# A change to a kernel

A Trainium2 kernel in raw Bass. Each change is traced through the code before it is run; then its result is given, and at the end why.

## The inputs

From the reference program:

~~~python
kernel_name = 'mk_seq_preln_d1_jaxref_r4_56402a'
_drawn_inputs = setup_inputs
def setup_inputs(seed: int=0):
    np.random.seed(seed)
    _w = jnp.asarray
    def _L0_attn_setup():
        import jax, jax.numpy as jnp
        import numpy as np
        EMBED_DIM = 512
        NUM_HEADS = 32
        HEAD_DIM = EMBED_DIM // NUM_HEADS
        BATCH = 2
        SEQ_LEN = 512
        key = jax.random.key(seed)
        ks = jax.random.split(key, 5)
        scale = 1.0 / np.sqrt(EMBED_DIM)
        x = jax.random.normal(ks[0], (BATCH, SEQ_LEN, EMBED_DIM), dtype=jnp.float32)
        Wq = jax.random.normal(ks[1], (EMBED_DIM, EMBED_DIM), dtype=jnp.float32) * scale
        Wk = jax.random.normal(ks[2], (EMBED_DIM, EMBED_DIM), dtype=jnp.float32) * scale
        Wv = jax.random.normal(ks[3], (EMBED_DIM, EMBED_DIM), dtype=jnp.float32) * scale
        Wo = jax.random.normal(ks[4], (EMBED_DIM, EMBED_DIM), dtype=jnp.float32) * scale
        return {'x': x, 'Wq': Wq, 'Wk': Wk, 'Wv': Wv, 'Wo': Wo}
    _L0_attn_in = _L0_attn_setup()
    def _L0_ffn_setup():
        import jax, jax.numpy as jnp
        import numpy as np
        HIDDEN = 512
        INTER = 1376
        LUT_SIZE = 16
        def _ghost_linear(x, idx, lut):
            w = lut[idx]
            return jnp.einsum('bsh,oh->bso', x, w)
        key = jax.random.key(seed)
        k_x, k_lut, k_g, k_u, k_d = jax.random.split(key, 5)
        x = jax.random.normal(k_x, (2, 1024, HIDDEN), dtype=jnp.float32)
        lut = jax.random.normal(k_lut, (LUT_SIZE,), dtype=jnp.float32) * 0.02
        gate_idx = jax.random.randint(k_g, (INTER, HIDDEN), 0, LUT_SIZE, dtype=jnp.int32)
        up_idx = jax.random.randint(k_u, (INTER, HIDDEN), 0, LUT_SIZE, dtype=jnp.int32)
        down_idx = jax.random.randint(k_d, (HIDDEN, INTER), 0, LUT_SIZE, dtype=jnp.int32)
        return {'x': x, 'lut': lut, 'gate_idx': gate_idx, 'up_idx': up_idx, 'down_idx': down_idx}
    _L0_ffn_in = _L0_ffn_setup()
    _d = {'L0_attn_x': _L0_attn_in['x'], 'L0_attn_Wq': _L0_attn_in['Wq'], 'L0_attn_Wk': _L0_attn_in['Wk'], 'L0_attn_Wv': _L0_attn_in['Wv'], 'L0_attn_Wo': _L0_attn_in['Wo'], 'L0_ffn_lut': _L0_ffn_in['lut'], 'L0_ffn_gate_idx': _L0_ffn_in['gate_idx'], 'L0_ffn_up_idx': _L0_ffn_in['up_idx'], 'L0_ffn_down_idx': _L0_ffn_in['down_idx']}
    _x0 = _d['L0_attn_x']
    _d['L0_attn_x'] = jax.random.normal(jax.random.fold_in(jax.random.key(seed), 1), (2, 2048, 512), dtype=_x0.dtype)
    del _x0
    return _d
def setup_inputs(seed=0):
    import zlib
    import numpy as np
    out = dict(_drawn_inputs(seed))
    spreads = {}
    factors = {}
    for name, (base, spread) in spreads.items():
        noise = np.random.default_rng([zlib.crc32(name.encode()), seed]).standard_normal(out[name].shape)
        drawn = base * np.exp(spread * noise) if base else spread * noise
        out[name] = jnp.asarray(drawn.astype(out[name].dtype))
    for name, factor in factors.items():
        out[name] = (out[name] * factor).astype(out[name].dtype)
    return out
~~~

## The kernel

This version passes the check below. Parts that the changes do not touch are left out, as marked.

~~~python
from contextlib import ExitStack
import concourse.bass as bass
from concourse import mybir
from concourse.alu_op_type import AluOpType as ALU
ACT = mybir.ActivationFunctionType
AX_X = mybir.AxisListType.X
F32 = mybir.dt.float32
# ... lines 8 to 14 stand in the diff
NEWTON = 3
KIB = 1024
def preln_attention_ghost_ffn(nc, x_in, wq_in, wk_in, wv_in, wo_in, lut_in, gate_in, up_in, down_in, out):
    B, S, D = x_in.shape
    I = gate_in.shape[0]
    LUT = lut_in.shape[0]
    K = D // P
    T = 4
    BT = T * P
    NG = B * S // BT
    GB = S // BT
    C = -(-I // P)
    HALF = LUT // 2
    SCALE = 1.0 / float((D // 32) ** 0.5)
# ... lines 29 to 36 stand in the diff
    ctx = ExitStack()
    with ctx:
        base = 16512
        def at(name, kib, shape, dt):
            return nc.alloc_sbuf_tensor_at(name, shape, dt, offset=base + int(kib * KIB))
        def sem(name):
# ... lines 43 to 49 stand in the diff
        m_lo = at("m_lo", 156, [P, K, D], F32R)
        x1 = [at("x1a", 164, [P, T, D], F32), at("x1b", 188, [P, T, D], F32)]
        h_hi = [at(f"h_hi{i}", 172 + 4 * i, [P, BT], F32R) for i in range(2)]
# ... lines 53 to 57 left out
        xn = at("xn", 196, [P, T, D], F32)
        xn_first = at("xn_first", 172, [P, T, D], F32)
        mat_x = [(at(f"mat_x_hi{b}", 60 + 32 * b, [P, K, D], F32R), at(f"mat_x_lo{b}", 68 + 32 * b, [P, K, D], F32R)) for b in range(B)]
        mat_y = [(at(f"mat_y_hi{b}", 76 + 32 * b, [P, K, D], F32R), at(f"mat_y_lo{b}", 84 + 32 * b, [P, K, D], F32R)) for b in range(B)]
        wa = (at("wa_hi", 132, [P, K, D], F32R), at("wa_lo", 140, [P, K, D], F32R))
        wb = (at("wb_hi", 164, [P, K, D], F32R), at("wb_lo", 124, [P, K, D], F32R))
        raw = [at(f"raw{i}", 184 + 2 * i, [P, D], F32) for i in range(2)]
        full = [at(f"full{i}", 178 + 2 * i, [P, D], F32) for i in range(2)]
        xg = [at(f"xg{i}", 76 + 8 * i, [P, T, D], F32) for i in range(2)]
        xg_hi = [at(f"xg_hi{i}", 108 + 4 * i, [P, D], F32R) for i in range(4)]
        xg_lo = [at(f"xg_lo{i}", 110 + 4 * i, [P, D], F32R) for i in range(4)]
# ... lines 69 to 78 stand in the diff
        lut_x = at("lut_x", 204.8125, [P, HALF], I32)
        bn = at("bn", 204.875, [P, T, 6], F32)
        mv = at("mv", 205, [P, T, 2], F32)
# ... lines 82 to 84 left out
        shift = [at(f"shift{i}", 205.3125 + i / 16, [P, T], F32) for i in range(2)]
        smax = at("smax", 205.4375, [P, 2 * K], F32)
        sbias = at("sbias", 205.5, [P, 2 * K], F32)
# ... lines 88 to 93 stand in the diff
        dve_steps = sem("dve_steps")
        idx_loaded = [sem(f"idx_loaded{i}") for i in range(2)]
# ... lines 96 to 101 stand in the diff
        xg_loaded = [sem(f"xg_loaded{i}") for i in range(2)]
        xg_stats = sem("xg_stats")
# ... lines 104 to 110 left out
        product_done = sem("product_done")
        product_taken = sem("product_taken")
        product_hi = sem("product_hi")
        product_lo = sem("product_lo")
# ... lines 115 to 119 left out
        m_stored = sem("m_stored")
# ... lines 121 to 143 left out
        GRAM, PROD, SCORE, TURN_V, MIX, FOLD = "gram", "prod", "score", "turn_v", "mix", "fold"
        groups = [(GRAM, 0), (GRAM, 1), (PROD, 0), (PROD, 1), (SCORE, 0), (SCORE, 1),
                  (TURN_V, 0), (MIX, 0), (MIX, 1), (FOLD, 0), (FOLD, 1)]
        number = {g: q for q, g in enumerate(groups)}
        LAST_ITEM = K * len(groups)
        WK, WQ, WO, WV = range(4)
        raws = [wk_in, wq_in, wo_in, wv_in]
        split_into = {WK: wa, WQ: wb, WO: wa}
        def product_bank(n):
            return bank[4 * (n // K % 2) + n % K]
        def result_of(n):
            (name, b), m = groups[n // K], n % K
# ... lines 156 to 182 stand in the diff
            if is_score(n):
                if is_score(n - 1):
                    timeline.append(("norm", n - 1))
                if not is_score(n + 1):
# ... lines 187 to 209 stand in the diff
                fixed = isinstance(j, int)
                self.n = 2 * j + off
                self.first = fixed and self.n == 0
                self.last = fixed and self.n == NG - 1
                self.parity = off % 2
                self.half = j + off // 2
            def next(self):
                return None if self.last else Block(self.j, self.off + 1)
# ... lines 218 to 240 left out
        def _(sp):
            def load_idx(u):
                c, kind = u // 3, u % 3
                if u >= 2:
                    sp.wait_ge(idx_cast, u - 1)
                n = rows(c)
                if kind < 2:
                    src = (gate_in, up_in)[kind][c * P:c * P + n, :]
                    sp.dma_start(idx_raw[u % 2][0:n, :], src).then_inc(idx_loaded[u % 2], 16)
                else:
# ... lines 251 to 256 stand in the diff
                    sp.wait_ge(product_done, K * number[(TURN_V, 0)] + r - K * WV - 1)
                elif r >= 2:
                    sp.wait_ge(raw_lo_done, r - 1)
# ... lines 260 to 282 stand in the diff
            def load_x(b):
                sp.dma_start(x1[b.parity][:], xb_dram[b.n]).then_inc(x_loaded[b.parity], 16)
            def store(b):
                sp.wait_ge(y_added, b.count(T, T - 1))
                sp.dma_start(ob_dram[b.n], x1[b.parity][:]).then_inc(out_stored[b.parity], 16)
            def reload_x(b):
                sp.wait_ge(out_stored[b.parity], 16 * b.half)
                load_x(b)
            def load_m(b):
                sp.wait_ge(attn_done, T * b.n)
# ... lines 293 to 300 stand in the diff
            store(Block(0, 0))
            reload_x(Block(0, 2))
            with sp.Fori(0, (NG - 4) // 2) as j:
# ... lines 304 to 308 left out
            load_m(Block(0, NG - 2))
            store(Block(0, NG - 3))
            reload_x(Block(0, NG - 1))
            store(Block(0, NG - 2))
            store(Block(0, NG - 1))
            for i in range(2):
                sp.wait_ge(out_stored[i], 16 * (NG // 2))
        @blk.gpsimd
        def _(pool):
# ... lines 318 to 323 stand in the diff
                                   pattern=[[-1, P]], channel_multiplier=1).then_inc(const_made, 1)
            def low(out_, whole, high):
                return pool.tensor_tensor(out_, whole, high.bitcast(F32), ALU.subtract)
            def weight_low(u):
                c, kind = u // 3, u % 3
# ... lines 329 to 337 stand in the diff
                        low(xg_lo[i % 4][:], xg_n[i % 4][:], xg_hi[i % 4][:]).then_inc(xg_lo_done, 1)
                if stage == "raw":
# ... lines 340 to 342 left out
                    hi, lo = split_into[w]
                    low(lo[:, k, :], raw[r % 2][:], hi[:, k, :]).then_inc(raw_lo_done, 1)
                if (stage == "take" and not is_score(arg)) or stage == "norm":
                    hi, lo = result_of(arg)
# ... lines 347 to 354 stand in the diff
                    pool.wait_ge(h_hi_done, b.count(C, c))
                    low(h_lo[c % 2][0:n, :], h_full[0:n, :], h_hi[c % 2][0:n, :]).then_inc(h_lo_done, 1)
                    if b.first:
                        for u in late_units(c):
                            weight_low(u)
            ffn(Block(0, 0))
# ... lines 361 to 374 stand in the diff
                elif step == "x2":
                    x2_high(Block(0, 0))
                else:
                    x_high(Block(0, 0), step)
# ... lines 379 to 384 left out
            def x_high(b, t):
                act.wait_ge(xt_turned, b.count(T, t))
                if not (b.first and t == 0):
                    act.wait_ge(attn_done, b.count(T, t - 1))
                else:
# ... lines 390 to 395 stand in the diff
            for stage, arg in timeline:
# ... lines 397 to 422 stand in the diff
                    def high(i):
                        act.wait_ge(xg_normed, i + 1)
                        if i >= 4:
                            act.wait_ge(xg_used, i - 3)
                        act.copy(xg_hi[i % 4][:], xg_n[i % 4][:]).then_inc(xg_hi_done, 1)
# ... lines 428 to 436 left out
                if stage == "raw":
# ... lines 438 to 440 left out
                    if w == WO:
                        act.wait_ge(product_done, K * (number[(PROD, 1)] + 1))
                    act.copy(split_into[w][0][:, k, :], raw[r % 2][:]).then_inc(raw_hi_done, 1)
                if stage == "take":
                    n = arg
                    hi, _ = result_of(n)
                    act.wait_ge(product_done, n + 1)
                    if n >= 2:
                        act.wait_ge(product_lo, n - 1)
                    if is_score(n):
                        s = n - K * number[(SCORE, 0)]
                        act.wait_ge(smax_done, s + 1)
                        act.mul(sbias[:, s:s + 1], smax[:, s:s + 1], -SCALE).then_inc(sbias_done, 1)
                        act.wait_ge(sbias_done, s + 1)
# ... lines 455 to 470 stand in the diff
                for c in range(C):
                    n = rows(c)
                    act.wait_ge(gate_done, b.count(C, c))
                    if not (b.first and c == 0):
                        act.wait_ge(h_done, b.count(C, c - 1))
                    act.activation(h_gate[0:n, :], bank[4][0:n, :], ACT.Silu).then_inc(silu_done, 1)
                    act.wait_ge(h_done, b.count(C, c))
                    if b.first and c == 0:
                        act.wait_ge(x2_turned, K)
                    if c >= 2:
                        act.wait_ge(down_done, b.count(C, c - 2))
                    elif not b.first:
                        act.wait_ge(down_done, b.count(C, -1))
                    act.copy(h_hi[c % 2][0:n, :], h_full[0:n, :]).then_inc(h_hi_done, 1)
# ... lines 485 to 487 left out
                    for step in preparation(b, c):
# ... lines 489 to 491 left out
                        elif step == "ln2":
                            act.wait_ge(xt_turned, b.next().count(T, T - 1))
# ... lines 494 to 496 left out
                if not b.last:
                    x2_high(b.next())
# ... lines 499 to 501 left out
        def _(pe):
            def products(out_, terms):
                last = None
                for i, ((lh, ll), (rh, rl)) in enumerate(terms):
                    for j, (a, b) in enumerate(((lh, rh), (ll, rh), (lh, rl))):
                        last = pe.matmul(out_, a, b, start=(i == 0 and j == 0), stop=(i == len(terms) - 1 and j == 2))
                return last
# ... lines 509 to 515 stand in the diff
                    pe.wait_ge(xt_lo_done, b.count(T, t - 1))
                for k in range(K):
                    last = pe.transpose(bank[6][:, k * P:(k + 1) * P], source[:, t, k * P:(k + 1) * P], ident[:])
# ... lines 519 to 524 stand in the diff
                    pe.wait_ge(m_loaded, 32 * b.half)
                products(bank[7][:], [((xt_hi[:, k, :], xt_lo[:, k, :]), (m_hi[:, k, :], m_lo[:, k, :]))
                                      for k in range(K)]).then_inc(attn_done, 1)
            def turn_x2(b, source, k):
# ... lines 529 to 532 left out
                for t in range(T):
                    last = pe.transpose(bank[6 + k % 2][:, t * P:(t + 1) * P], source[:, t, k * P:(k + 1) * P], ident[:])
                last.then_inc(x2_turned, 1)
            operands = {PROD: (mat_x, wa), SCORE: (wb, mat_y), MIX: (mat_x, wa), FOLD: (wb, mat_y)}
            before = {PROD: GRAM, SCORE: PROD, MIX: SCORE, FOLD: MIX}
            weight = {PROD: WK, SCORE: WQ, MIX: WO}
            pe.wait_ge(const_made, 4)
            for stage, arg in timeline:
                if stage == "idx":
                    u, c, kind = arg, arg // 3, arg % 3
                    n = rows(c)
# ... lines 544 to 552 stand in the diff
                        else:
                            last = pe.transpose(turned[0:n, k * P:(k + 1) * P], idx_bf[u % 2][:, k * P:k * P + n], ident_bf[:])
                    last.then_inc(idx_turned, 1)
# ... lines 556 to 571 stand in the diff
                            pe.wait_ge(product_done, K * (batch + 1))
# ... lines 573 to 581 stand in the diff
                        pe.wait_ge(raw_loaded[r % 2], 16 * (r // 2 + 1))
                        for k in range(K):
                            last = pe.transpose(product_bank(n)[:, k * P:(k + 1) * P], raw[r % 2][:, k * P:(k + 1) * P], ident[:])
                        last.then_inc(product_done, 1)
                        continue
                    left, right = operands[name]
                    left = left[b] if name in (PROD, MIX) else left
                    right = right if name in (PROD, MIX) else right[b]
                    pe.wait_ge(product_lo, K * (number[(before[name], b)] + 1))
                    if name in weight:
                        pe.wait_ge(raw_lo_done, K * (weight[name] + 1))
                    else:
                        pe.wait_ge(product_lo, K * (number[(TURN_V, 0)] + 1))
                    products(product_bank(n)[:], [([a[:, k, m * P:(m + 1) * P] for a in left], [a[:, k, :] for a in right])
                                                  for k in range(K)]).then_inc(product_done, 1)
# ... lines 597 to 603 left out
            def ffn(b):
                def down(c):
                    n = rows(c)
                    pe.wait_ge(h_lo_done, b.count(C, c))
                    if c == 0 and not b.first:
                        pe.wait_ge(y_added, b.count(T, -1))
                    if b.first:
                        pe.wait_ge(w_lo_done, 3 * c + 3)
                    for t in range(T):
                        tokens = slice(t * P, (t + 1) * P)
                        hi, lo = h_hi[c % 2][0:n, tokens], h_lo[c % 2][0:n, tokens]
                        w = w_hi[c][0:n, 2, :], w_lo[c][0:n, 2, :]
                        for j, (a, x) in enumerate(((hi, w[0]), (lo, w[0]), (hi, w[1]))):
                            last = pe.matmul(bank[t][:], a, x, start=(c == 0 and j == 0), stop=(c == C - 1 and j == 2))
                    last.then_inc(down_done, 1)
                for c in range(C):
# ... lines 620 to 622 left out
                    for kind, done, read in ((0, gate_done, silu_done), (1, up_done, h_done)):
                        if b.first:
                            pe.wait_ge(w_lo_done, 3 * c + kind + 1)
                        if not (b.first and c == 0):
                            pe.wait_ge(read, b.count(C, c - 1))
# ... lines 628 to 647 left out
        def _(dve):
            class Steps:
                base, n = 0, 0
            def step(ins):
                Steps.n += 1
                ins.then_inc(dve_steps, 1)
                return Steps.base + Steps.n
            def need(value):
                dve.wait_ge(dve_steps, value)
            def norm_stats(x, which, done):
                for t in range(T):
                    last = dve.bn_stats(bn[:, t, :], x[:, t, :])
                need(step(last))
                dve.memset(tmp[:], 0.0)
                for t in range(T):
                    last = dve.bn_aggr(mv[:, t, :], bn[:, t, :])
# ... lines 664 to 667 left out
                for _ in range(NEWTON):
                    need(step(dve.tensor_tensor(tmp[:], y[:], y[:], ALU.mult)))
                    need(step(dve.scalar_tensor_tensor(out=tmp[:], in0=tmp[:], scalar=-0.5, in1=var[:], op0=ALU.mult, op1=ALU.mult)))
                    need(step(dve.scalar_tensor_tensor(out=y[:], in0=tmp[:], scalar=1.5, in1=y[:], op0=ALU.add, op1=ALU.mult)))
                dve.scalar_tensor_tensor(out=shift[which][:], in0=mv[:, :, 0], scalar=-1.0, in1=y[:], op0=ALU.mult,
                                         op1=ALU.mult).then_inc(done, 1)
            STEPS_PER_NORM = 4 + 3 * NEWTON
            def leaf(tile, j, used=None):
                if used is not None:
                    need(used)
                return step(dve.tensor_scalar(tile[:].bitcast(I32), high_mask[:], lut_x[:, j:j + 1], lut[:, j:j + 1].bitcast(I32),
                                              ALU.bitwise_and, ALU.bitwise_xor))
# ... lines 680 to 718 stand in the diff
                                  xt_hi[:].rearrange("p k s -> p (k s)").bitcast(F32), ALU.subtract).then_inc(xt_lo_done, 1)
            def add_attention(b, t):
                dve.wait_ge(attn_done, b.count(T, t))
                dve.wait_ge(ln1_done, b.count(T, t))
                dve.tensor_tensor(x1[b.parity][:, t, :], bank[7][:], x1[b.parity][:, t, :], ALU.add).then_inc(x1_done, 1)
            def x2_low(b):
                for k in range(K):
                    dve.wait_ge(x2_hi_done, b.count(K, k))
                    dve.tensor_tensor(x2t_lo[:, k, :], bank[6 + k % 2][:], x2t_hi[:, k, :].bitcast(F32),
                                      ALU.subtract).then_inc(x2_lo_done, 1)
            def stats1(b):
                dve.wait_ge(x_loaded[b.parity], 16 * (b.half + 1))
                if not b.first:
                    dve.wait_ge(ln1_done, b.count(T, -1))
                norm_stats(x1[b.parity], 0, ln1_stats)
            def stats2(b):
                dve.wait_ge(x1_done, b.count(T, T - 1))
                if not b.first:
# ... lines 737 to 746 stand in the diff
                    if g >= 2:
                        dve.wait_ge(xg_normed, T * (g - 1))
                    norm_stats(xg[g % 2], g % 2, xg_stats)
                if stage == "take" and is_score(arg):
                    s = arg - K * number[(SCORE, 0)]
                    dve.wait_ge(product_done, arg + 1)
                    dve.reduce_max(smax[:, s:s + 1], product_bank(arg)[:], AX_X).then_inc(smax_done, 1)
                if stage == "norm":
# ... lines 755 to 762 stand in the diff
                        stats1(first)
                    elif arg == "ln2":
                        stats2(first)
                    elif arg == "x2":
                        x2_low(first)
                    else:
                        x_low(first, arg)
                        add_attention(first, arg)
            def ffn(b):
                for c in range(C):
                    n = rows(c)
                    dve.wait_ge(up_done, b.count(C, c))
                    dve.wait_ge(silu_done, b.count(C, c))
                    if not (b.first and c == 0):
                        dve.wait_ge(h_lo_done, b.count(C, c - 1))
# ... lines 778 to 785 stand in the diff
                        elif s == "stats2":
                            stats2(b.next())
                        elif s[0] == "turn":
                            x_low(b.next(), s[1])
                        elif s[0] == "attend":
                            add_attention(b.next(), s[1])
                if not b.last:
                    x2_low(b.next())
                dve.wait_ge(down_done, b.count(C, C - 1))
                for t in range(T):
                    dve.tensor_tensor(x1[b.parity][:, t, :], bank[t][:], x1[b.parity][:, t, :], ALU.add).then_inc(y_added, 1)
            ffn(first)
            begun, pairs = Steps.n, (NG - 2) // 2
# ... lines 799 to 808 left out
def kernel(**inputs):
# ... lines 810 to 815 left out
    for name, arg in zip(_INS, _ARGS):
        a = _np.ascontiguousarray(inputs[name])
        arrays[f"in_{name}"] = a
        args[arg] = nc.dram_tensor(f"in_{name}", a.shape, _mybir.dt.from_np(a.dtype), kind="ExternalInput").ap()
# ... lines 820 to 824 left out
~~~

## The check

Each version is built for the chip and then run in the instruction-level simulator with its race detector on. The run must end, and the outputs must be finite and agree with the reference within bounds. A version can fail by a data race, a semaphore race, a deadlock, NaN or inf, wrong values, a read of memory that it has not written, or a refusal by the build. The simulator fills memory that was never written with NaN and refuses most reads of bytes that still belong to an earlier tile.

## Change 1, to the kernel above

~~~diff
--- before.py
+++ after.py
@@ -8,7 +8,7 @@
 F32R = mybir.dt.float32r
 BF16 = mybir.dt.bfloat16
 I32 = mybir.dt.int32
-I16 = mybir.dt.int16
+U8 = mybir.dt.uint8
 P = 128
 EPS = 1e-5
 RSQRT_SEED = float(0x5F3759DF)
@@ -29,8 +29,8 @@
     def rows(c):
         return min(P, I - c * P)
     U = 3 * C
-    U_IDX_EARLY = 15
     U_EARLY = 21
+    LOOKS_GRAM, LOOKS_CHAIN = 8, 6
     assert (D, K, C, NG, GB, LUT) == (512, 4, 11, 8, 4, 16)
     xb_dram = x_in.rearrange("b s d -> (b s) d").rearrange("(n p t) d -> n p t d", p=P, t=T)
     ob_dram = out.rearrange("b s d -> (b s) d").rearrange("(n p t) d -> n p t d", p=P, t=T)
@@ -43,7 +43,6 @@
             return ctx.enter_context(nc.semaphore(name))
         w_hi = [at(f"w_hi{c}", 12 * c, [P, 3, D], F32R) for c in range(C)]
         w_lo = [at(f"w_lo{c}", 12 * c + 6, [P, 3, D], F32R) for c in range(C)]
-        idx_t = [at(f"idx_t{c}", 12 * c + 9, [P, 3, D], I16) for c in range(C)]
         x2t_hi = at("x2t_hi", 132, [P, K, BT], F32R)
         x2t_lo = at("x2t_lo", 140, [P, K, BT], F32R)
         m_hi = at("m_hi", 148, [P, K, D], F32R)
@@ -69,10 +68,12 @@
         xg_n = [at(f"xg_n{i}", 148 + 2 * i, [P, D], F32) for i in range(4)]
         idx_raw = [at(f"idx_raw{i}", 172 + 2 * i, [P, D], I32) for i in range(2)]
         idx_bf = [at(f"idx_bf{i}", 176 + 1 * i, [P, D], BF16) for i in range(2)]
+        idx_out = [at(f"idx_out{i}", 182 + i / 2, [P, D], U8) for i in range(4)]
         picked = [at("picked0", 188, [P, D], F32), at("picked1", 190, [P, D], F32)]
         part = [at(f"part{i}", kib, [P, D], F32) for i, kib in enumerate((192, 194, 196, 205.75))]
         high_mask = at("high_mask", 198, [P, D], I32)
-        bit_mask = [at(f"bit_mask{i}", 200 + i, [P, D], I16) for i in range(3)]
+        bit_mask = [at(f"bit_mask{i}", 200 + i / 2, [P, D], U8) for i in range(3)]
+        idx_in = [at(f"idx_in{i}", 201.5 + i / 2, [P, D], U8) for i in range(4)]
         ident = at("ident", 204, [P, P], F32)
         ident_bf = at("ident_bf", 204.5, [P, P], BF16)
         lut = at("lut", 204.75, [P, LUT], F32)
@@ -88,6 +89,7 @@
         ssum = at("ssum", 205.5625, [P, 2 * K], F32)
         srec = at("srec", 205.625, [P, 2 * K], F32)
         bank = [ctx.enter_context(nc.psum_tensor(f"bank{i}", [P, D], F32)) for i in range(8)]
+        idx_dram = nc.dram_tensor("idx_scratch", (U, P, D), U8).ap()
         m_dram = nc.dram_tensor("m_scratch", (B, 2, P, K * D), F32).ap()
         const_made = sem("const_made")
         lut_loaded = sem("lut_loaded")
@@ -96,6 +98,11 @@
         idx_cast = sem("idx_cast")
         idx_turned = sem("idx_turned")
         idx_laid = sem("idx_laid")
+        idx_stored = [sem(f"idx_stored{i}") for i in range(4)]
+        idx_back = [sem(f"idx_back{i}") for i in range(4)]
+        idx_cleared = sem("idx_cleared")
+        mirrored = sem("mirrored")
+        mirror_taken = sem("mirror_taken")
         picked_done = sem("picked_done")
         w_hi_done = sem("w_hi_done")
         w_lo_done = sem("w_lo_done")
@@ -156,27 +163,49 @@
             if name == TURN_V:
                 return [a[:, :, m * P:(m + 1) * P] for a in wb]
             pair = {GRAM: mat_x[b], SCORE: mat_x[b], PROD: mat_y[b], MIX: mat_y[b],
-                    FOLD: (m_hi, m_lo) if b == 0 else mat_x[1]}[name]
-            return [a[:, m, :] for a in pair]
+                    FOLD: (m_hi, m_lo) if b == 0 else wa}[name]
+            first = gram_first(m) if name == GRAM else 0
+            return [a[:, m, first:] for a in pair]
         def as_result(n, tile):
-            return tile[:].rearrange("p (k d) -> p k d", k=K) if groups[n // K][0] == TURN_V else tile[:]
+            name, m = groups[n // K][0], n % K
+            if name == TURN_V:
+                return tile[:].rearrange("p (k d) -> p k d", k=K)
+            return tile[:, gram_first(m):] if name == GRAM else tile[:]
+        def gram_first(m):
+            return P * min(m, K - 2)
         def is_score(n):
             return groups[n // K][0] == SCORE
+        OPS = 19
         timeline = []
-        quarters = iter([(u, q) for u in range(U_IDX_EARLY) for q in range(4)])
-        def build(n):
-            timeline.extend(("build", x) for _, x in zip(range(n), quarters))
+        looked = [0]
+        def look(n, limit):
+            for _ in range(min(n, OPS * limit - looked[0])):
+                timeline.append(("look", looked[0]))
+                looked[0] += 1
+                if looked[0] % OPS == 0:
+                    timeline.append(("built", looked[0] // OPS - 1))
+        def room(n):
+            return 15 if n < K * (number[(MIX, 0)] + 1) else 18 if n < K * (number[(FOLD, 0)] + 1) else 21
+        idx_per_block = [5, 4, 4, 5, 0, 5, 5, 5]
+        assert sum(idx_per_block) == U
+        U_HIGH_BANKS = sum(idx_per_block[0:GB])
+        U_BEFORE_MIRROR = U - idx_per_block[-1]
+        u = 0
         for g in range(NG):
-            if g < U_IDX_EARLY // 3:
-                timeline += [("idx", u) for u in range(3 * g, 3 * g + 3)]
+            timeline += [("idx", u + i) for i in range(idx_per_block[g])]
+            u += idx_per_block[g]
             timeline.append(("gram", g))
             if 3 <= g < 7:
                 w, k0 = divmod(2 * (g - 3), K)
                 timeline += [("raw", (w, k0)), ("raw", (w, k0 + 1))]
             if g == GB:
                 timeline += [("take", n) for n in range(K)]
-            build(2 if g else 0)
+            if g == NG - 2:
+                timeline.append(("mirror", 0))
+            look(0 if g < 2 else LOOKS_GRAM, 15)
         for n in range(K, LAST_ITEM):
+            if n == K * number[(PROD, 1)]:
+                timeline.append(("mirror", 1))
             if n >= 2 * K:
                 timeline.append(("product", n))
             timeline.append(("take", n))
@@ -187,23 +216,20 @@
                     timeline.append(("norm", n))
                 if n < K * (number[(SCORE, 0)] + 1):
                     timeline.append(("raw", (WO, n % K)))
-            build(1 + (n % 5 == 0))
-        build(4 * U)
-        quarters = iter([(u, q) for u in range(U_IDX_EARLY, U_EARLY) for q in range(4)])
-        for i in range(3):
-            n_idx = (U - U_IDX_EARLY) // 3
-            timeline += [("idx", U_IDX_EARLY + n_idx * i + x) for x in range(n_idx)]
-            build(4)
+            look(LOOKS_CHAIN, room(n))
         timeline.append(("first", "ln1"))
-        build(2)
         for t in range(T):
+            look(8, U_EARLY)
             timeline.append(("first", t))
-            build(2)
+        look(8, U_EARLY)
         timeline.append(("first", "ln2"))
-        build(4 * U)
+        look(8, U_EARLY)
         timeline.append(("first", "x2"))
+        look(OPS * U_EARLY, U_EARLY)
         def late_units(c):
             return [u for u in range(U_EARLY, U) if (u - U_EARLY) * 9 // (U - U_EARLY) == c]
+        def idx_bank(u):
+            return bank[(4 if u < U_HIGH_BANKS else 0) + u % 4][:].bitcast(BF16)
         class Block:
             def __init__(self, j, off):
                 self.j, self.off = j, off
@@ -251,6 +277,9 @@
                     src = down_in[:, c * P:c * P + n].rearrange("(k p) i -> p k i", p=P)
                     dst = idx_raw[u % 2][:, :].rearrange("p (k i) -> p k i", k=K)[:, :, 0:n]
                     sp.dma_start(dst, src).then_inc(idx_loaded[u % 2], 16)
+            def store_idx(u):
+                sp.wait_ge(idx_laid, u + 1)
+                sp.dma_start(idx_dram[u], idx_out[u % 4][:]).then_inc(idx_stored[u % 4], 16)
             def load_raw(w, k):
                 r = K * w + k
                 if r >= K * WV + 2:
@@ -260,23 +289,25 @@
                 sp.dma_start(raw[r % 2][:], raws[w][k * P:(k + 1) * P, :]).then_inc(raw_loaded[r % 2], 16)
             sp.dma_start(xg[0][:], xb_dram[0]).then_inc(xg_loaded[0], 16)
             for stage, arg in timeline:
-                if stage == "idx" and arg < U_IDX_EARLY:
+                if stage == "idx":
                     load_idx(arg)
+                    if arg:
+                        store_idx(arg - 1)
                 if stage == "gram" and arg + 1 < NG:
                     if arg >= 1:
                         sp.wait_ge(xg_normed, T * arg)
                     sp.dma_start(xg[(arg + 1) % 2][:], xb_dram[arg + 1]).then_inc(xg_loaded[(arg + 1) % 2], 16)
                 if stage == "raw":
+                    if arg == (WO, 0):
+                        store_idx(U - 1)
                     load_raw(*arg)
             load_raw(WV, 0)
             load_raw(WV, 1)
-            load_idx(U_IDX_EARLY)
-            load_idx(U_IDX_EARLY + 1)
             load_raw(WV, 2)
             load_raw(WV, 3)
             def flat(tile):
                 return tile[:].rearrange("p k d -> p (k d)").bitcast(F32)
-            for b, pair in enumerate(((m_hi, m_lo), mat_x[1])):
+            for b, pair in enumerate(((m_hi, m_lo), wa)):
                 sp.wait_ge(product_lo, K * (number[(FOLD, b)] + 1))
                 for i in range(2):
                     sp.dma_start(m_dram[b, i], flat(pair[i])).then_inc(m_stored, 16)
@@ -293,8 +324,6 @@
                 for i, half in enumerate((m_hi, m_lo)):
                     sp.dma_start(flat(half), m_dram[b.half // (GB // 2), i]).then_inc(m_loaded, 16)
             load_x(Block(0, 0))
-            for u in range(U_IDX_EARLY + 2, U):
-                load_idx(u)
             sp.wait_ge(w_lo_done, U)
             load_x(Block(0, 1))
             sp.wait_ge(m_stored, 16 * 2 * B)
@@ -318,6 +347,8 @@
             pool.dma_start(lut[:], lut_in.rearrange("(a n) -> a n", a=1).to_broadcast([P, LUT])).then_inc(lut_loaded, 16)
             pool.memset(ident[:], 0.0).then_inc(const_made, 1)
             pool.memset(ident_bf[:], 0.0).then_inc(const_made, 1)
+            for tile in idx_out:
+                pool.memset(tile[:], 0).then_inc(idx_cleared, 1)
             pool.wait_ge(const_made, 2)
             for one in (ident, ident_bf):
                 pool.affine_select(out=one[:], in_=one[:], compare_op=ALU.not_equal, fill=1.0, base=0,
@@ -329,9 +360,6 @@
                 pool.wait_ge(w_hi_done, u + 1)
                 low(w_lo[c][:, kind, :], picked[u % 2][:], w_hi[c][:, kind, :]).then_inc(w_lo_done, 1)
             for stage, arg in timeline:
-                if stage == "idx" and arg == U_IDX_EARLY:
-                    pool.wait_ge(m_stored, 16 * 2 * B)
-                    pool.memset(idx_t[C - 1][:], 0).then_inc(const_made, 1)
                 if stage == "gram":
                     for i in range(T * arg, T * arg + T):
                         pool.wait_ge(xg_hi_done, i + 1)
@@ -347,8 +375,8 @@
                     pool.wait_ge(product_hi, arg + 1)
                     pool.wait_ge(product_taken, arg + 1)
                     low(lo, as_result(arg, full[arg % 2]), hi).then_inc(product_lo, 1)
-                if stage == "build" and arg[1] == 3:
-                    weight_low(arg[0])
+                if stage == "built":
+                    weight_low(arg)
             def ffn(b):
                 for c in range(C):
                     n = rows(c)
@@ -361,14 +389,24 @@
             every_block(pool, ffn)
         @blk.scalar
         def _(act):
+            def fetch_idx(u):
+                act.wait_ge(idx_stored[u % 4], 16 * (u // 4 + 1))
+                act.dma_start(idx_in[u % 4][:], idx_dram[u]).then_inc(idx_back[u % 4], 16)
             def weight_high(u):
                 c, kind = u // 3, u % 3
                 act.wait_ge(picked_done, u + 1)
+                if u + 4 < U:
+                    fetch_idx(u + 4)
+                if u == 15:
+                    act.wait_ge(product_done, K * (number[(MIX, 0)] + 1))
+                if u == 18:
+                    act.wait_ge(product_done, K * (number[(FOLD, 0)] + 1))
+                if u == 21:
+                    act.wait_ge(product_done, LAST_ITEM)
                 act.copy(w_hi[c][:, kind, :], picked[u % 2][:]).then_inc(w_hi_done, 1)
             def turn_first(step):
                 if step == "ln1":
                     act.wait_ge(product_lo, LAST_ITEM)
-                    act.wait_ge(idx_turned, U)
                     normalise(Block(0, 0), xn_first, 0)
                 elif step == "ln2":
                     normalise(Block(0, 0), xn_first, 1)
@@ -390,6 +428,8 @@
                     act.wait_ge(product_done, K * (number[(TURN_V, 0)] + 1))
                 act.copy(xt_hi[:].rearrange("p k s -> p (k s)"), bank[6][:]).then_inc(xt_hi_done, 1)
             def x2_high(b):
+                if b.first:
+                    act.wait_ge(m_stored, 16 * 2 * B)
                 for k in range(K):
                     act.wait_ge(x2_turned, b.count(K, k))
                     act.copy(x2t_hi[:, k, :], bank[6 + k % 2][:]).then_inc(x2_hi_done, 1)
@@ -397,26 +437,20 @@
                 if stage == "idx":
                     u, c, kind = arg, arg // 3, arg % 3
                     n = rows(c)
-                    act.wait_ge(idx_loaded[u % 2], 16 * (u // 2 + 1))
-                    if u >= 2:
-                        act.wait_ge(idx_turned, u - 1)
-                    src, dst = idx_raw[u % 2][:, :], idx_bf[u % 2][:, :]
-                    if kind < 2:
-                        src, dst = src[0:n, :], dst[0:n, :]
-                    else:
-                        src, dst = (a.rearrange("p (k i) -> p k i", k=K)[:, :, 0:n] for a in (src, dst))
-                    act.copy(dst, src).then_inc(idx_cast, 1)
                     act.wait_ge(idx_turned, u + 1)
-                    if u == U_IDX_EARLY:
-                        act.wait_ge(m_stored, 16 * 2 * B)
-                        act.wait_ge(const_made, 5)
-                    src = bank[4 + u % 4][:].bitcast(BF16)[:, 0:D].rearrange("p (k i) -> p k i", k=K)
-                    dst = idx_t[c][:, kind, :].rearrange("p (k i) -> p k i", k=K)
+                    if u == 0:
+                        act.wait_ge(idx_cleared, 4)
+                    if u >= 4:
+                        act.wait_ge(idx_stored[u % 4], 16 * (u // 4))
+                    src = idx_bank(u)[:, 0:D].rearrange("p (k i) -> p k i", k=K)
+                    dst = idx_out[u % 4][:].rearrange("p (k i) -> p k i", k=K)
                     if kind < 2:
                         src, dst = src[:, :, 0:n], dst[:, :, 0:n]
                     else:
                         src, dst = src[0:n], dst[0:n]
                     act.copy(dst, src).then_inc(idx_laid, 1)
+                    if 4 <= u < 8:
+                        fetch_idx(u - 4)
                 if stage == "gram":
                     g = arg
                     act.wait_ge(xg_stats, g + 1)
@@ -455,16 +489,26 @@
                         act.activation(full[n % 2][:], product_bank(n)[:], ACT.Exp, bias=sbias[:, s:s + 1], scale=SCALE,
                                        accum_out=ssum[:, s:s + 1]).then_inc(product_taken, 1)
                     else:
+                        if n == K * number[(FOLD, 1)]:
+                            act.wait_ge(product_done, K * (number[(MIX, 1)] + 1))
                         act.copy(hi, as_result(n, product_bank(n))).then_inc(product_hi, 1)
-                        act.copy(full[n % 2][:], product_bank(n)[:]).then_inc(product_taken, 1)
+                        act.copy(as_result(n, full[n % 2]), as_result(n, product_bank(n))).then_inc(product_taken, 1)
                 if stage == "norm":
                     n, s = arg, arg - K * number[(SCORE, 0)]
                     act.wait_ge(srec_done, s + 1)
                     act.activation(full[n % 2][:], full[n % 2][:], ACT.Copy, scale=srec[:, s:s + 1]).then_inc(snorm_done, 1)
                     act.wait_ge(snorm_done, s + 1)
                     act.copy(result_of(n)[0], full[n % 2][:]).then_inc(product_hi, 1)
-                if stage == "build" and arg[1] == 3:
-                    weight_high(arg[0])
+                if stage == "mirror":
+                    hi, lo = mat_x[arg]
+                    turned = bank[4 * arg:4 * arg + 3]
+                    act.wait_ge(mirrored, arg + 1)
+                    for whole, half in zip(turned, (hi, lo)):
+                        act.copy(half[:, 2:K, 0:2 * P], whole[:].rearrange("p (k d) -> p k d", k=2))
+                    act.copy(hi[:, 1, 0:P], turned[2][:, 0:P])
+                    act.copy(lo[:, 1, 0:P], turned[2][:, P:2 * P]).then_inc(mirror_taken, 1)
+                if stage == "built":
+                    weight_high(arg)
                 if stage == "first":
                     turn_first(arg)
             def ffn(b):
@@ -509,7 +553,7 @@
             def turn_x(b, source, t):
                 pe.wait_ge(ln1_done, b.count(T, t))
                 if b.first and t == 0:
-                    pe.wait_ge(idx_laid, U)
+                    pe.wait_ge(product_taken, LAST_ITEM)
                 elif t == 0:
                     pe.wait_ge(x2_lo_done, b.count(K, -1))
                 else:
@@ -519,6 +563,8 @@
                 last.then_inc(xt_turned, 1)
             def attend(b, t):
                 pe.wait_ge(xt_lo_done, b.count(T, t))
+                if b.first and t == 0:
+                    pe.wait_ge(product_lo, K * (number[(FOLD, 0)] + 1))
                 if t:
                     pe.wait_ge(x1_done, b.count(T, t - 1))
                 if not (isinstance(b.n, int) and b.n < 2):
@@ -544,9 +590,11 @@
                     pe.wait_ge(idx_cast, u + 1)
                     if u >= 4:
                         pe.wait_ge(idx_laid, u - 3)
-                    if u == U_IDX_EARLY:
-                        pe.wait_ge(product_taken, LAST_ITEM)
-                    turned = bank[4 + u % 4][:].bitcast(BF16)
+                    if u == U_HIGH_BANKS:
+                        pe.wait_ge(product_taken, K)
+                    if u == U_BEFORE_MIRROR:
+                        pe.wait_ge(mirror_taken, 1)
+                    turned = idx_bank(u)
                     for k in range(K):
                         if kind < 2:
                             last = pe.transpose(turned[:, k * P:k * P + n], idx_bf[u % 2][0:n, k * P:(k + 1) * P], ident_bf[0:n, 0:n])
@@ -556,16 +604,16 @@
                 if stage == "gram":
                     g, batch = arg, arg // GB
                     if g == GB:
-                        pe.wait_ge(idx_laid, U_IDX_EARLY)
+                        pe.wait_ge(idx_laid, U_HIGH_BANKS)
                     for i in range(T * g, T * g + T):
                         pe.wait_ge(xg_lo_done, i + 1)
                         start, stop = i % (T * GB) == 0, i % (T * GB) == T * GB - 1
                         hi, lo = xg_hi[i % 4], xg_lo[i % 4]
                         for m in range(K):
-                            rows_of = slice(m * P, (m + 1) * P)
+                            rows_of, cols = slice(m * P, (m + 1) * P), slice(gram_first(m), D)
                             for j, (a, b) in enumerate(((hi, hi), (lo, hi), (hi, lo))):
-                                last = pe.matmul(bank[4 * batch + m][:], a[:, rows_of], b[:], start=start and j == 0,
-                                                 stop=stop and j == 2)
+                                last = pe.matmul(bank[4 * batch + m][:, cols], a[:, rows_of], b[:, cols],
+                                                 start=start and j == 0, stop=stop and j == 2)
                             if stop:
                                 last.then_inc(product_done, 1)
                         if stop:
@@ -573,9 +621,26 @@
                             pe.sem_inc(xg_used, 1)
                         else:
                             last.then_inc(xg_used, 1)
+                if stage == "mirror":
+                    b = arg
+                    pe.wait_ge(product_lo, K * (b + 1))
+                    pe.wait_ge(product_taken, K * (b + 1))
+                    if b == 0:
+                        pe.wait_ge(idx_laid, U_BEFORE_MIRROR)
+                    pairs = [(0, 2), (1, 2), (0, 3), (1, 3)]
+                    for i, half in enumerate(mat_x[b]):
+                        source = half[:].bitcast(F32)
+                        for j, (row, col) in enumerate(pairs):
+                            pe.transpose(bank[4 * b + i][:, j * P:(j + 1) * P], source[:, row, col * P:(col + 1) * P], ident[:])
+                        last = pe.transpose(bank[4 * b + 2][:, i * P:(i + 1) * P], source[:, 0, P:2 * P], ident[:])
+                    last.then_inc(mirrored, 1)
                 if stage == "product":
                     n = arg
                     (name, b), m = groups[n // K], n % K
+                    if name == PROD and m == 0:
+                        pe.wait_ge(mirror_taken, b + 1)
+                        if b == 0:
+                            pe.wait_ge(idx_laid, U)
                     pe.wait_ge(product_taken, n - 2 * K + 1)
                     if name == TURN_V:
                         r = K * WV + m
@@ -680,39 +745,51 @@
             def merge(bit, keep, other, ready):
                 need(ready)
                 return step(dve.copy_predicated(keep[:], bit_mask[bit][:], other[:]))
-            def build_quarter(u, q, made):
+            def look_up(u):
                 r, (x, y, z, w) = picked[u % 2], part
-                c, kind = u // 3, u % 3
-                if q == 0:
-                    dve.wait_ge(idx_laid, u + 1)
-                    if u >= 1:
-                        dve.wait_ge(picked_done, u)
-                    if u >= 2:
-                        dve.wait_ge(w_lo_done, u - 1)
-                    idx = idx_t[c][:, kind, :]
-                    mask = step(dve.tensor_scalar(high_mask[:], idx, float(HALF), -1.0, ALU.is_ge, ALU.mult))
-                    for bit in range(3):
-                        step(dve.tensor_scalar(bit_mask[bit][:], idx, 1 << bit, None, ALU.bitwise_and))
-                    need(mask)
-                    leaf(r, 0)
-                    made["x"] = leaf(x, 1)
-                if q == 1:
-                    leaf(y, 2)
-                    z3 = leaf(z, 3)
-                    made["rx"] = merge(0, r, x, made["x"])
-                    made["yz"] = merge(0, y, z, z3)
-                if q == 2:
-                    leaf(x, 4, made["rx"])
-                    made["ry"] = merge(1, r, y, made["yz"])
-                    w5 = leaf(w, 5)
-                    leaf(z, 6)
-                    made["xw"] = merge(0, x, w, w5)
-                if q == 3:
-                    y7 = leaf(y, 7, made["ry"])
-                    zy = merge(0, z, y, y7)
-                    xz = merge(1, x, z, zy)
-                    need(xz)
-                    dve.copy_predicated(r[:], bit_mask[2][:], x[:]).then_inc(picked_done, 1)
+                idx = idx_in[u % 4]
+                dve.wait_ge(idx_back[u % 4], 16 * (u // 4 + 1))
+                if u >= 1:
+                    dve.wait_ge(picked_done, u)
+                if u >= 2:
+                    dve.wait_ge(w_lo_done, u - 1)
+                mask = step(dve.tensor_scalar(high_mask[:], idx[:], float(HALF), -1.0, ALU.is_ge, ALU.mult))
+                yield
+                for bit in range(3):
+                    step(dve.tensor_scalar(bit_mask[bit][:], idx[:], 1 << bit, None, ALU.bitwise_and))
+                    yield
+                need(mask)
+                leaf(r, 0)
+                yield
+                x1_ = leaf(x, 1)
+                yield
+                leaf(y, 2)
+                yield
+                z3 = leaf(z, 3)
+                yield
+                rx = merge(0, r, x, x1_)
+                yield
+                yz = merge(0, y, z, z3)
+                yield
+                leaf(x, 4, rx)
+                yield
+                ry = merge(1, r, y, yz)
+                yield
+                w5 = leaf(w, 5)
+                yield
+                leaf(z, 6)
+                yield
+                xw = merge(0, x, w, w5)
+                yield
+                y7 = leaf(y, 7, ry)
+                yield
+                zy = merge(0, z, y, y7)
+                yield
+                xz = merge(1, x, z, zy)
+                yield
+                need(xz)
+                dve.copy_predicated(r[:], bit_mask[2][:], x[:]).then_inc(picked_done, 1)
+                yield
             def x_low(b, t):
                 dve.wait_ge(xt_hi_done, b.count(T, t))
                 dve.tensor_tensor(xt_lo[:].rearrange("p k s -> p (k s)"), bank[6][:],
@@ -737,10 +814,22 @@
                     dve.wait_ge(ln2_done, b.count(T, -1))
                 norm_stats(x1[b.parity], 1, ln2_stats)
             first = Block(0, 0)
-            made = {}
+            looks = (None for u in range(U) for _ in look_up(u))
             dve.wait_ge(lut_loaded, 16)
             need(step(dve.tensor_tensor(lut_x[:], lut[:, 0:HALF].bitcast(I32), lut[:, HALF:LUT].bitcast(I32), ALU.bitwise_xor)))
             for stage, arg in timeline:
+                if stage == "idx":
+                    u, c, kind = arg, arg // 3, arg % 3
+                    n = rows(c)
+                    dve.wait_ge(idx_loaded[u % 2], 16 * (u // 2 + 1))
+                    if u >= 2:
+                        dve.wait_ge(idx_turned, u - 1)
+                    src, dst = idx_raw[u % 2][:, :], idx_bf[u % 2][:, :]
+                    if kind < 2:
+                        src, dst = src[0:n, :], dst[0:n, :]
+                    else:
+                        src, dst = (a.rearrange("p (k i) -> p k i", k=K)[:, :, 0:n] for a in (src, dst))
+                    dve.tensor_copy(dst, src).then_inc(idx_cast, 1)
                 if stage == "gram":
                     g = arg
                     dve.wait_ge(xg_loaded[g % 2], 16 * (g // 2 + 1))
@@ -755,8 +844,8 @@
                     s = arg - K * number[(SCORE, 0)]
                     dve.wait_ge(product_taken, arg + 1)
                     dve.reciprocal(srec[:, s:s + 1], ssum[:, s:s + 1]).then_inc(srec_done, 1)
-                if stage == "build":
-                    build_quarter(*arg, made)
+                if stage == "look":
+                    next(looks)
                 if stage == "first":
                     if arg == "ln1":
                         dve.wait_ge(xg_normed, T * NG)
@@ -778,8 +867,8 @@
                     dve.tensor_tensor(h_full[0:n, :], bank[5][0:n, :], h_gate[0:n, :], ALU.mult).then_inc(h_done, 1)
                     if b.first:
                         for u in late_units(c):
-                            for q in range(4):
-                                build_quarter(u, q, made)
+                            for _ in range(OPS):
+                                next(looks)
                     for s in preparation(b, c):
                         if s == "stats1":
                             stats1(b.next())
~~~

### Trace

1. Hunks in order.
 - U8 replaces I16; `U_IDX_EARLY` goes, `LOOKS_*` arrive.
 - `idx_t` goes. `idx_out` (182 to 184 KiB), `idx_in` (201.5 to 203.5), U8 `bit_mask` (200 to 201.5), DRAM `idx_scratch` and new semaphores arrive.
 - GRAM results start at column `gram_first(m)`; FOLD 1 goes to `wa`.
 - The timeline gets `look`, `built`, `mirror` and 33 early `idx` units.
 - SP stores index tiles. Pool clears `idx_out`. ACT lays, fetches, mirrors and guards weight writes.
 - PE changes index banks, trims the Gram product and transposes for the mirror.
 - DVE takes the index cast and a 19-step generator.

2. Space. `idx_out` ends at 184, where `raw0` begins; `full1` ends at 182. `idx_in` ends at 203.5, below `ident` at 204. No simultaneous early users overlap.

3. Index counts. The blocks give 5, 4, 4, 5, 0, 5, 5, 5, total 33. Units 0–17 use banks 4–7 while Gram batch 0 holds 0–3. Gram 4 waits `idx_laid` 18. Unit 18 uses bank 2 after `product_taken` 4, and ACT takes products 0–3 in block 4, before idx 18. Units 18–27 precede mirror 0, which waits `idx_laid` 28. Unit 28, bank 0, waits `mirror_taken` 1. PROD 0 waits `idx_laid` 33. Banks close.

4. Can the index pipe lock? SP at unit u loads u after cast of u-2, then stores u-1 after its lay. ACT at unit 4 needs the store of 0, issued at SP's unit 1. ACT at unit 32 needs store 28, issued at SP's unit 29. DVE at unit 7 needs unit 5 turned; PE reaches it after gram 0, whose inputs need only DVE's gram 0, already issued. Store 32 sits at raw (WO, 0), before any fetch of 32. No cycle.

5. Fetches. Fetch 0–3 come at ACT's units 4–7; fetch u+4 comes after `picked_done` u+1, so DVE has finished reading that slot. Looks start in block 2: 8 per block gives 48. Built 0 is at look 19, in block 4, and issues fetch 4; unit 4's first look is number 77, at n = 8. Fetch 17 comes at weight 13, while store 17 is issued in block 5. Two stores on one semaphore cannot overlap, because the lay of u+4 waits for store u.

6. Generator. The yields number 1+3+4+2+1+1+1+1+1+1+1+1+1 = 19, equal to `OPS`. `picked_done` is issued before yield 19. Dependencies: `rx` needs x, which is later than r and bit 0; x gets leaf 4 after `rx`; z gets leaf 6 after `ry` waited for `yz`; y gets 7 after `ry`; `zy`, `xz` and the last merge each wait. Interleaved steps only raise the counter. The next unit waits `picked_done` before rewriting masks. The select tree still gives leaves 0–7.

7. Are the U8 operands legal? The AND has U8 in and out; the comparison has U8 in and int32 out, giving 0 or -1. The predicate mask is an integer tile of matching shape. The Trainium skill does not name a mask width. Pool's U8 memset and DVE's int32 to bf16 copy touch SBUF only. ACT reads bf16 PSUM and writes SBUF, which the PSUM page permits. Values below 16 are exact.

8. Short units. Units 30 and 31 lay 96 of each 128 columns; unit 32 lays 96 rows. The rest holds units 26, 27 and 28, written and below 16. Consumers slice `0:n` for the down weights, so the stale part stays finite and unused there; the gate and up slices are left out.

9. Gram symmetry. Rows 0 to 3 start at columns 0, 128, 256, 256. Missing blocks are (1,0), (2,0), (2,1), (3,0), (3,1). Banks 0 and 1 hold the transposes of (0,2), (1,2), (0,3), (1,3) for hi and lo. ACT's `half[:, 2:K, 0:2*P]`, viewed as two rows of 256, puts them in (2,0), (2,1), (3,0), (3,1). Bank 2 supplies (1,0). Each Gram bank is one group started once, and the skipped columns are never taken. PE waits `product_lo` and `product_taken`; PROD waits `mirror_taken`. Mirror 1 precedes product 12 and uses banks 4–6 after take 7. Closed by `pe.wait_ge(mirror_taken, b + 1)`.

10. Weight aliases. Units 15–17 occupy 60–72, `mat_x` 0, last read by MIX 0: the wait is 32. Units 18–20 occupy 72–84, which includes `mat_y` 0, read by FOLD 0: the wait is 40. Units 21 up reach 132, covering `mat_x` 1, `mat_y` 1 and `wb_lo`: the wait is 44. Looks total 216 before n = 32, under 285, so `room` does not force a future unit. FOLD 1 writes `wa` after MIX 1; x2t at 132–148 waits for `m_stored` 64 in `x2_high`.

11. First block. `xn_first` (172–180) overlaps index staging and `full0`. ACT has waited for every `idx_turned`, and `product_lo` 44 closes Pool's read. PE's bank 6 waits `product_taken` 44; `attend` waits for FOLD 0's low half. Block 1's x load waits `w_lo_done` 33, so the later `xn` over `idx_in` is after all looks.

12. Is `idx_out` free when FFN scratch uses 182–184? ACT's lays await stores only up to unit 28. Stores 29–32 are awaited by fetches at weights 25–28, after FFN begins. The scratch addresses are in omitted lines 53–57, though the surrounding map makes an alias likely. Before FFN, `x2_high` waits all `m_stored`, whose DMAs were issued later on the same SP queue. The DMA page says a later descriptor's completion on one engine's queue implies earlier reads finished, which helps when both DMAs use the same 16 engines; these 128-partition transfers do. These stores are only read from SBUF, so that statement fits. It is not a direct semaphore wait, and it remains the weak place.

13. Forecast. No certain fault appears. The riskiest new access is FFN scratch over the last `idx_out` stores, covered by `act.wait_ge(m_stored, 16 * 2 * B)` through queue read order; if the detector ignores that order, a data race is the likely failure. The riskiest mirrored data closes at PE's `mirror_taken` wait. A pass is expected.

Verdict before the run: it passes the check (chance of passing: 66 in 100).

### Result

The version passed the check.

## Why change 1 passed

A near version failed with a data race:

~~~text
RaceCondition: Single-core race (core 0)
READ(ident_bf_140) without proper synchronization with prior op WRITE(ident_bf_140) which is Pool instruction #14, but this READ is only synchronized with Pool instructions through #9.
Prior Instruction I-442 :  PL TensorScalarAffineSelect out=[dt.bfloat16@ident_bf_140_set:[[128, 128], [1, 128]]] in=[R[Pool_val_1065353216_443], dt.bfloat16@ident_bf_140_set:[[128, 128], [1, 128]]] base=0 pattern=[[-1, 128]] channel_multiplier=1 compare_op=AluOpType.not_equal fill_value=nan  update:S[const_made]++1
[cut]
~~~

From that version to this one:

~~~diff
--- before.py
+++ after.py
@@ -101,4 +101,5 @@
         idx_stored = [sem(f"idx_stored{i}") for i in range(4)]
         idx_back = [sem(f"idx_back{i}") for i in range(4)]
+        idx_cleared = sem("idx_cleared")
         mirrored = sem("mirrored")
         mirror_taken = sem("mirror_taken")
@@ -348,5 +349,5 @@
             pool.memset(ident_bf[:], 0.0).then_inc(const_made, 1)
             for tile in idx_out:
-                pool.memset(tile[:], 0).then_inc(const_made, 1)
+                pool.memset(tile[:], 0).then_inc(idx_cleared, 1)
             pool.wait_ge(const_made, 2)
             for one in (ident, ident_bf):
@@ -439,5 +440,5 @@
                     act.wait_ge(idx_turned, u + 1)
                     if u == 0:
-                        act.wait_ge(const_made, 6)
+                        act.wait_ge(idx_cleared, 4)
                     if u >= 4:
                         act.wait_ge(idx_stored[u % 4], 16 * (u // 4))
~~~

The easiest place to break is the constant count. Pool adds to `const_made` twice with the memsets of `ident` and `ident_bf` and twice with `affine_select`, while PE waits once with `pe.wait_ge(const_made, 4)` before it transposes through either tile. That wait means "identities finished" only while those four are the first four increments.

This change adds four Pool memsets of `idx_out`, issued before the selects. It keeps them off that count with `pool.memset(tile[:], 0).then_inc(idx_cleared, 1)`, and ACT waits `idx_cleared` 4 before its first write there.

In the near version the same memsets incremented `const_made`. The total became 8, and 4 was reached at the second `idx_out` memset. PE could then read `ident_bf` before its select. The message says so: the read is ordered only through Pool instruction #9, while the select is #14; #9 is likely that second memset.

The rule comes from the code and the message: a threshold wait proves only those increments that must precede its count. The old fifth increment, from the `idx_t` memset, came later in the timeline and had its own wait, so it could not meet the 4.

The trace in hindsight. The forecast was right. Recounts agree: 33 units, 18 before Gram 4, 28 before the mirror, 19 yields, 216 looks before item 32, and waits of 32, 40 and 44.

The pass rests on steps 3 to 6 and 9 to 11. The real near fault was not reached: step 1 mentions only "new semaphores", and no step counts `const_made` against PE's 4 or names `idx_cleared`. Step 13 ranks the `idx_out` scratch alias as riskiest instead.

Step 12 rested on left-out scratch addresses. The run settles that the checker accepts the version, and so the mask operands left open in step 7. It does not settle the read order on a chip.

To carry over. When a change adds instructions ahead of existing increments of a counted semaphore, recount every threshold on it, and check that the new work either has its own semaphore or cannot meet an old wait early.
